# A change to a kernel

A Trainium2 kernel in raw Bass. Each change is traced through the code before it is run; then its result is given, and at the end why.

## The inputs

The reference program's inputs, by name, type and shape:

~~~text
x: float32 [6250, 128]
src: int32 [100000]
dst: int32 [100000]
edge_attr_16: float32 [100000, 16]
edge_type_8: int32 [100000]
edge_weight1: float32 [100000, 1]
L0_gnn_W_l: float32 [128, 128]
L0_gnn_b_l: float32 [128]
L0_gnn_W_r: float32 [128, 128]
L1_gnn_weight: float32 [8, 128, 128]
L1_gnn_bias: float32 [128]
L2_gnn_W: float32 [5, 256, 256]
L2_gnn_w_ih: float32 [768, 256]
L2_gnn_w_hh: float32 [768, 256]
L2_gnn_b_ih: float32 [768]
L2_gnn_b_hh: float32 [768]
L2_gnn_l0_w: float32 [256, 384]
L2_gnn_l0_b: float32 [256]
L2_gnn_l1_w: float32 [128, 256]
L2_gnn_l1_b: float32 [128]
L3_gnn_eW1: float32 [272, 128]
L3_gnn_eb1: float32 [128]
L3_gnn_eW2: float32 [128, 128]
L3_gnn_eb2: float32 [128]
L3_gnn_nW1: float32 [256, 128]
L3_gnn_nb1: float32 [128]
L3_gnn_nW2: float32 [128, 128]
L3_gnn_nb2: float32 [128]
~~~

## The kernel

This version passes the check below. Parts that the changes do not touch are left out, as marked.

~~~python
from contextlib import ExitStack
import concourse.bass as bass
from concourse import mybir
F32 = mybir.dt.float32
I32 = mybir.dt.int32
ALU = mybir.AluOpType
ACT = mybir.ActivationFunctionType
AX = mybir.AxisListType
D = 128
LANES = 125
TILES = 50
NODES = LANES * TILES
PAIRS = TILES // 2
PAIR = 2 * LANES
EDGE_COLS = 800
RELS = 8
ATTR = 16
HALF = 4
RING = 8
G_HALVES = 4
G_RING = G_HALVES * HALF
SLOT = 128
CHUNKS = -(-((LANES * EDGE_COLS + TILES * (SLOT - 1)) // SLOT) // (8 * HALF)) * 8 * HALF
TURNS = CHUNKS // G_RING
DEEP = 8
FETCH = 4
# ... lines 27 to 29 left out
REC2 = 2 + ATTR
STATE = 2 * D
# ... lines 32 to 34 left out
class Steps:
    def __init__(self, eng, sem, start=0):
        self.eng, self.sem, self.done = eng, sem, start
    def __call__(self, ins):
        ins.then_inc(self.sem, 1)
        self.done = self.done + 1
        self.eng.wait_ge(self.sem, self.done)
def semaphores(nc, c):
# ... lines 43 to 46 left out
    def sem(name):
        made.append(nc.alloc_semaphore(name))
        return made[-1]
    c.callback(clear)
    return sem
def tables(nc, c):
    def dram(name, shape, dt=F32):
        return nc.dram_tensor(f"{name}_table", shape, dt, kind="Internal").ap()
# ... lines 55 to 60 stand in the diff
        rel=dram("rel", (NODES * RELS, D)),
        state=dram("state", (NODES, STATE)),
        xcol=dram("xcol", (NODES, D)),
    )
def constants(nc, K):
    with ExitStack() as c:
        sem = semaphores(nc, c)
# ... lines 68 to 72 left out
        def _(pool):
            pool.iota(iota_i[:], pattern=[[1, 128]], base=0, channel_multiplier=0).then_inc(made, 1)
            pool.iota(chunk_i[:], pattern=[[1, TILE_COLS]], base=0, channel_multiplier=TILE_COLS).then_inc(made, 1)
# ... lines 76 to 79 left out
            pool.affine_select(out=K["ident"][:], in_=K["ident"][:], compare_op=ALU.not_equal, fill=1.0,
                               base=0, pattern=[[-1, 128]], channel_multiplier=1).then_inc(made, 1)
            pool.affine_select(out=K["before"][:], in_=K["ones"][:], compare_op=ALU.is_gt, fill=0.0,
                               base=0, pattern=[[1, 128]], channel_multiplier=-1).then_inc(made, 1)
        @block.vector
        def _(dve):
            dve.wait_ge(made, 2)
            dve.tensor_copy(K["iota_row"][:], iota_i[:]).then_inc(cast, 1)
            dve.tensor_copy(K["chunk_no"][:], chunk_i[:]).then_inc(cast, 1)
def sort_edges(nc, K, T, scattered, src, dst, edge_attr, edge_type, edge_weight):
    with ExitStack() as c:
        def sb(name, shape, dt=F32):
# ... lines 92 to 97 stand in the diff
        bucket = sb("bucket", [L, C])
        lane = [sb("dst_lane", [L, C]), sb("src_lane", [L, C])]
# ... lines 100 to 109 stand in the diff
        chunks = sb("chunks", [128, TILES])
        chunks_end = sb("chunks_end", [128, TILES])
        base = sb("base", [L, TILES])
        over = sb("over", [128, TILE_COLS, TILES])
        tile_f = sb("tile_f", [128, TILE_COLS])
        tile_i = [sb("tile1_i", [128, TILE_COLS], I32), sb("tile2_i", [128, TILE_COLS], I32)]
# ... lines 116 to 122 stand in the diff
        step_s = sem("dve_step")
        hist_done, counted = sem("hist_done"), sem("counted")
        tile_done, tile_out = sem("tile_done"), sem("tile_out")
# ... lines 126 to 131 stand in the diff
        def _(sp):
            for t, a in ((key_i[0], dst), (key_i[1], src)):
# ... lines 134 to 140 stand in the diff
            sp.wait_ge(filled, 4)
            slots2 = T["slots2"].rearrange("(p e q) w -> p e (q w)", p=128, e=8)
            for e in range(8):
                sp.dma_start(slots2[:, e, :], fill2[:].rearrange("p q w -> p (q w)")).then_inc(filled_rows, 16)
            for k in range(2):
# ... lines 146 to 152 stand in the diff
            pool.wait_ge(filled, 1)
            pool.memset(K["rec"][:, :, 1:2], -1.0).then_inc(filled, 1)
            pool.memset(fill2[:], 0.0).then_inc(filled, 1)
# ... lines 156 to 203 stand in the diff
                pe.wait_ge(hist_done, k + 1)
                pe.matmul(count_ps[0:L, 0, 0:TILES], K["before"][0:L, 0:L], hist[:], start=True, stop=True)
                pe.matmul(count_ps[:, 1, 0:TILES], K["ones"][0:L, :], hist[:], start=True, stop=True)\
                    .then_inc(counted, 1)
        @block.vector
        def _(dve):
            step = Steps(dve, step_s)
            step(dve.memset(ones_c[:], 1.0))
# ... lines 212 to 218 stand in the diff
                step(dve.tensor_scalar(tmp_i[:], key[k][:], 1.0 / TILES, -0.49, ALU.mult, ALU.add))
                step(dve.tensor_copy(lane[k][:], tmp_i[:]))
                step(dve.scalar_tensor_tensor(bucket[:], lane[k][:], -float(TILES), key[k][:], ALU.mult, ALU.add))
                step(dve.tensor_single_scalar(tmp[:], bucket[:], 0.0, ALU.is_lt))
                step(dve.tensor_tensor(lane[k][:], lane[k][:], tmp[:], ALU.subtract))
                step(dve.scalar_tensor_tensor(bucket[:], tmp[:], float(TILES), bucket[:], ALU.mult, ALU.add))
# ... lines 225 to 227 left out
                at = step.done
                with dve.Fori(0, TILES) as t:
                    step.done = at + t
                    step(dve.tensor_scalar(tmp[:], bucket[:], K["iota_row"][0:L, bass.ds(t, 1)], 0.0,
                                           ALU.is_equal, ALU.add, accum_out=hist[:, bass.ds(t, 1)]))
# ... lines 233 to 239 left out
                step(dve.tensor_tensor(total[:], chunks_end[:], chunks[:], ALU.subtract))
                step(dve.tensor_scalar(total[:], total[:], float(SLOT), -1.0, ALU.mult, ALU.add))
                step(dve.tensor_tensor(base[:], total[0:L, :], count_ps[0:L, 0, 0:TILES], ALU.add))
                step(dve.tensor_tensor(
                    over[:], chunks_end[:, None, :].to_broadcast([128, TILE_COLS, TILES]),
                    K["chunk_no"][:, :, None].to_broadcast([128, TILE_COLS, TILES]), ALU.is_le))
# ... lines 246 to 269 stand in the diff
        block = c.enter_context(nc.Block())
        @block.sync
        def _(sp):
            sp.dma_start(K["rec"][:, 0:CHUNKS, :].rearrange("p q w -> p (q w)"),
                         T["slots1"].rearrange("(p q) w -> p (q w)", p=128)).then_inc(loaded, 16)
# ... lines 275 to 278 left out
class GatherSems:
    def __init__(self, make, row_in, name):
        self.name = name
        def sem(n):
            return make(f"{name}_{n}")
        self.idx_staged = sem("idx_staged")
        self.issued = sem("issued")
# ... lines 286 to 295 left out
def gather_sum(nc, K, S, rnd, table, word, width, by_row=False, weighted=False, count=False):
    NPS = 4
    onehot, rows, idx = K["onehot"], K["rows"], K["idx"]
# ... lines 299 to 301 left out
    with ExitStack() as c:
# ... lines 303 to 316 left out
        def _(pool):
            with pool.Fori(0, TURNS) as i:
                for r in range(G_RING):
                    if r % HALF == 0:
                        pool.wait_ge(S.idx_staged, (rnd * TURNS + i) * G_HALVES + (r // HALF + 1))
                        pool.sem_inc(S.issued, 1)
                    pool.indirect_dma_start(
                        out=rows[:, r, 0:width], out_offset=None, in_=table,
                        in_offset=bass.IndirectOffsetOnAxis(ap=idx[:, r:r + 1], axis=0)).then_inc(S.row_in[r // HALF], 16)
        @block.tensor
        def _(pe):
            pe.sem_inc(S.summed, G_RING)
            with pe.Fori(0, TURNS) as i:
                for r in range(G_RING):
                    if r % HALF == 0:
                        pe.wait_ge(S.onehot, rnd * (TURNS * G_HALVES + 1) + i * G_HALVES + (r // HALF + 1))
                        pe.wait_ge(S.row_in[r // HALF], (rnd * TURNS + i) * (16 * HALF) + 16 * HALF)
# ... lines 334 to 347 left out
        def _(dve):
# ... lines 349 to 352 left out
                        ins = dve.tensor_scalar(onehot[:, h, k, :], K["iota_row"][:, 0:LANES], slot[:, 1:2],
                                                slot[:, 3:4], ALU.is_equal, ALU.mult)
                else:
                    ins = dve.tensor_tensor(onehot[:, h], K["iota_row"][:, None, 0:LANES].to_broadcast([128, HALF, LANES]),
                                            rec[:, bass.ds(chunk, HALF), 1:2].to_broadcast([128, HALF, LANES]),
                                            ALU.is_equal)
# ... lines 359 to 364 left out
            dve.wait_ge(S.zeroed, rnd + (2 if count else 1))
# ... lines 366 to 391 left out
ROWS_A, ROWS_B = 0, TILES * D
# ... lines 393 to 417 left out
    def sb(n, shape, dt=F32):
        return c.enter_context(nc.sbuf_tensor(f"{name}_{n}", shape, dt))
    make = semaphores(nc, c)
    def sem(n):
        return make(f"{name}_{n}")
# ... lines 423 to 425 left out
def layer0_nodes(nc, K, T, x, w_l, b_l, w_r, rel_weight):
    c, sb, sem, bank = phase(nc, "l0")
    with c:
# ... lines 429 to 435 left out
        norm = Norm(sb, sem)
# ... lines 437 to 440 left out
        staged = sem("staged")
# ... lines 442 to 467 left out
        def _(pool):
            def stage(g):
                pool.tensor_copy(xs[:], xrows[:, bass.ds(g * 2, 2), :]).then_inc(staged, 1)
                pool.tensor_copy(aggs[:], agg[:, bass.ds(g * PAIR, PAIR)]).then_inc(staged, 1)
# ... lines 472 to 546 left out
        def _(dve):
# ... lines 548 to 550 left out
            at = step.done
# ... lines 552 to 576 left out
def layer1_nodes(nc, K, T, bias):
    c, sb, sem, bank = phase(nc, "l1")
    with c:
        bias_all = sb("bias_all", [LANES, D])
        y, x2 = sb("y", [LANES, 2, D]), sb("x2", [LANES, 2, D])
        norm = Norm(sb, sem)
# ... lines 583 to 585 left out
        tr_ok, tr_free = sem("tr_ok"), sem("tr_free")
        block = c.enter_context(nc.Block())
        sums = rows_of(K["agg"], ROWS_A)
        rows = rows_of(K["state"], ROWS_B)
# ... lines 590 to 616 left out
        def _(dve):
# ... lines 618 to 620 left out
            with dve.Fori(0, PAIRS) as g:
                step.done = g * (2 + LN_STEPS) + 1
                pair = bass.ds(g * 2, 2)
# ... lines 624 to 630 left out
def first_state(nc, K, T):
    c, sb, sem, bank = phase(nc, "fs")
    with c:
# ... lines 634 to 636 left out
        rows = rows_of(K["state"], ROWS_B)
        @block.sync
        def _(sp):
            state = T["state"].rearrange("(p t) w -> p t w", p=LANES)
# ... lines 641 to 648 left out
        def _(dve):
            dve.memset(zeros[:], 0.0).then_inc(cleared, 1)
            dve.wait_ge(stored, 16 * 7)
            dve.memset(K["state"][:, NODES:2 * NODES], 0.0).then_inc(cleared, 1)
def gated_weights(nc, K, w_ih, w_hh, b_ih, b_hh, l0_w, l1_w):
    c, sb, sem, bank = phase(nc, "gw")
    with c:
# ... lines 656 to 666 left out
        loaded, tr_ok, tr_used = sem("loaded"), sem("tr_ok"), sem("tr_used")
# ... lines 668 to 676 left out
        def _(pe):
            pe.wait_ge(loaded, 16 * 6)
            for n, (src, _) in enumerate(jobs):
                if n >= 2:
                    pe.wait_ge(tr_used, n - 1)
                pe.transpose(tr[n % 2][:, 0:128], src, K["ident"][:]).then_inc(tr_ok, 1)
        @block.scalar
        def _(act):
            for n, (_, dst) in enumerate(jobs):
                act.wait_ge(tr_ok, n + 1)
                act.copy(dst, tr[n % 2][:, 0:128]).then_inc(tr_used, 1)
# ... lines 688 to 693 left out
class WeightSems:
    def __init__(self, make):
        def sem(n):
            return make(f"cw_{n}")
        self.loaded, self.tr_ok, self.wt_ok, self.prod_ok = sem("loaded"), sem("tr_ok"), sem("wt_ok"), sem("prod_ok")
def combined_weight(nc, K, S, rnd, w):
    c, sb, sem, bank = phase(nc, "cw")
    with c:
# ... lines 702 to 712 left out
        def _(pe):
            pe.wait_ge(S.loaded, rnd * 16 + 16)
# ... lines 715 to 718 left out
            last.then_inc(S.tr_ok, 1)
            pe.wait_ge(S.wt_ok, rnd + 1)
# ... lines 721 to 727 left out
        def _(act):
            act.wait_ge(S.tr_ok, rnd + 1)
            act.copy(wt[:].rearrange("p m s -> p (m s)"), tr[:]).then_inc(S.wt_ok, 1)
            act.wait_ge(S.prod_ok, rnd + 1)
# ... lines 732 to 734 left out
        def _(dve):
            dve.wait_ge(S.prod_ok, rnd + 1)
            for s in range(2):
                dve.tensor_copy(K["w_comb"][:, s, N3:GATES], prod[2 * s + 1][:, 0:N3])
class GateSems:
    def __init__(self, make):
        def sem(n):
            return make(f"gru_{n}")
        self.r_ps, self.z_ps, self.n_ps, self.h_ps = sem("r_ps"), sem("z_ps"), sem("n_ps"), sem("h_ps")
# ... lines 744 to 756 stand in the diff
        w_comb, w_hh = K["w_comb"], K["w_hh_t"]
        base = rnd * PAIRS
        credit = rnd * (PAIRS + 1)
        def half(b, s):
            return b[:, s * PAIR:(s + 1) * PAIR]
        @block.tensor
        def _(pe):
            def gates(g, first):
                cols = bass.ds(g * PAIR, PAIR)
# ... lines 766 to 774 left out
                if not first:
                    pe.wait_ge(S.r_ok, base + g)
                product(r_b, 0, True, True).then_inc(S.r_ps, 1)
                if not first:
                    pe.wait_ge(S.t_ok, base + g)
                product(h_b, 2, False, True).then_inc(S.h_ps, 1)
                if not first:
                    pe.wait_ge(S.u_ok, base + g)
                product(n_b, 2, True, False).then_inc(S.n_ps, 1)
                if not first:
                    pe.wait_ge(S.z_ok, base + g)
                product(z_b, 1, True, True).then_inc(S.z_ps, 1)
            def rows(g):
                pe.wait_ge(S.new_ok, base + g + 1)
                pe.wait_ge(S.row_ok, credit + g + 1)
# ... lines 790 to 793 left out
                last.then_inc(S.tr_ok, 1)
            pe.sem_inc(S.tr_ok, 1)
# ... lines 796 to 801 left out
        def _(act):
            def gate(g):
                act.wait_ge(S.r_ps, base + g + 1)
                act.activation(gr[:, 0, :], half(r_b, 0), ACT.Sigmoid, bias=K["b_rz"][:, 0:1])
                act.activation(gr[:, 1, :], half(r_b, 1), ACT.Sigmoid, bias=K["b_rz"][:, 1:2]).then_inc(S.r_ok, 1)
                act.wait_ge(S.z_ps, base + g + 1)
                act.activation(gz[:, 0, :], half(z_b, 0), ACT.Sigmoid, bias=K["b_rz"][:, 2:3])
                act.activation(gz[:, 1, :], half(z_b, 1), ACT.Sigmoid, bias=K["b_rz"][:, 3:4]).then_inc(S.z_ok, 1)
                act.wait_ge(S.u_ok, base + g + 1)
                act.activation(ng[:, 0, :], u[:, 0, :], ACT.Tanh, bias=K["b_n"][:, 0, 0:1])
                act.activation(ng[:, 1, :], u[:, 1, :], ACT.Tanh, bias=K["b_n"][:, 0, 1:2]).then_inc(S.n_ok, 1)
            def rows(g):
                act.wait_ge(S.tr_ok, credit + g + 2)
                act.wait_ge(S.row_free, credit + g + 1)
                act.copy(row[:].rearrange("p j w -> p (j w)"), tr[0:LANES, :]).then_inc(S.row_ok, 1)
            act.sem_inc(S.row_ok, 1)
            gate(0)
            with act.Fori(0, PAIRS - 1) as g:
                act.wait_ge(S.new_ok, base + g + 1)
                gate(g + 1)
                rows(g)
            rows(PAIRS - 1)
        @block.vector
# ... lines 825 to 832 stand in the diff
                    last = dve.scalar_tensor_tensor(u[:, s, :], half(h_b, s), K["b_n"][:, 1, s:s + 1], gr[:, s, :],
                                                    ALU.add, ALU.mult)
                step(last)
                dve.sem_inc(S.t_ok, 1)
                dve.wait_ge(S.n_ps, base + g + 1)
                step(dve.tensor_tensor(u[:], u[:], n_b[:, 0:2 * PAIR].rearrange("p (s n) -> p s n", s=2), ALU.add))
# ... lines 839 to 858 stand in the diff
                sp.wait_ge(S.row_ok, credit + g + 2)
                sp.dma_start(table[:, bass.ds(g * 2, 2), :], row[:]).then_inc(S.stored, 16)
                sp.wait_ge(S.stored, (base + g) * 16 + 16)
                sp.sem_inc(S.row_free, 1)
def layer2_nodes(nc, K, T, l0_b, l1_b, e_w1, e_b1):
    c, sb, sem, bank = phase(nc, "l2")
    with c:
# ... lines 866 to 872 left out
        norm = Norm(sb, sem)
        xt_ps, hid_ps, y_ps, x3t_ps, proj_ps = (bank(n) for n in ("xt_ps", "hid_ps", "y_ps", "x3t_ps", "proj_ps"))
        loaded, staged, step_s = sem("loaded"), sem("staged"), sem("step")
# ... lines 876 to 880 left out
        rows, source_rows = rows_of(K["agg"], ROWS_A), rows_of(K["agg"], ROWS_B)
        state = transposed(K["state"], 2)
        LOADED = 16 * 6
        @block.sync
        def _(sp):
            sp.dma_start(rows, T["x2"].rearrange("(p t) f -> p t f", p=LANES)).then_inc(loaded, 16)
# ... lines 887 to 900 left out
        def _(pool):
            def stage(g):
                pool.tensor_copy(xs[:], rows[:, bass.ds(g * 2, 2), :]).then_inc(staged, 1)
# ... lines 904 to 906 left out
            with pool.Fori(0, PAIRS - 1) as g:
# ... lines 908 to 910 left out
                pool.tensor_copy(rows[:, bass.ds(g * 2, 2), :], x3[:]).then_inc(x3_kept, 1)
            pool.wait_ge(x3_ok, PAIRS)
            pool.tensor_copy(rows[:, TILES - 2:TILES, :], x3[:]).then_inc(x3_kept, 1)
        @block.tensor
        def _(pe):
            def front(g):
                pe.wait_ge(staged, g + 1)
# ... lines 918 to 1006 left out
def edge_mlp(nc, K, T, row_in, e_w1, e_w2, e_b2):
    c, sb, sem, bank = phase(nc, "l3")
    with c:
# ... lines 1010 to 1025 left out
        idx_ok, issued, onehot_ok = sem("idx_ok"), sem("issued"), sem("onehot_ok")
        tr_ps_ok, tr_ok = sem("tr_ps_ok"), sem("tr_ok")
# ... lines 1028 to 1049 left out
        def wait_slots(eng, i, off):
            turn = off // DEEP if i is None else i + off // DEEP
            eng.wait_ge(slots_in[off % DEEP], turn * 16 + 16)
        @block.sync
        def _(sp):
# ... lines 1055 to 1060 left out
            table = T["slots2"].rearrange("(p q) w -> p q w", p=128)
# ... lines 1062 to 1072 left out
        def _(pool):
            with pool.Fori(0, HALVES // FETCH) as i:
                for q in range(FETCH):
                    pool.wait_ge(idx_ok, i * FETCH + (q + 1))
                    pool.sem_inc(issued, 1)
                    for k in range(HALF):
                        r = q * HALF + k
                        pool.indirect_dma_start(
                            out=gathered[:, q, k * D:(k + 1) * D], out_offset=None, in_=T["xcol"],
                            in_offset=bass.IndirectOffsetOnAxis(ap=idx[:, r:r + 1], axis=0)).then_inc(row_in[q], 16)
        @block.tensor
        def _(pe):
            def step(i, off):
                if exists(i, off + 1):
                    q = (off + 1) % DEEP
                    wait_half(pe, onehot_ok, i, off + 1)
                    wait_half(pe, tr_ok, i, off)
                    for k in range(HALF):
                        pe.transpose(onehot_ps[0:LANES, k * SLOT:(k + 1) * SLOT], onehot[:, q, k, :], K["ident"][:])
                    pe.transpose(slots_ps[0:HALF * REC2, 0:SLOT], slots[:, q].rearrange("p k w -> p (k w)"), K["ident"][:])\
                        .then_inc(tr_ps_ok, 1)
                if exists(i, off):
                    tiles = tiles_of(nc, pe, K["tile2"], number(i, off))
                    wait_half(pe, tr_ok, i, off)
                    wait_half(pe, pre1_ok, i, off - 1)
                    pe.matmul(hid_ps[:], slots_t[:, off % 2, :], w_attr[:], start=True, stop=False)
                    for k, tile in enumerate(tiles):
                        last = pe.matmul(hid_ps[:, k * D:(k + 1) * D],
                                         onehot_t[:, off % 2, k * SLOT:(k + 1) * SLOT],
                                         source_rows[:, bass.ds(tile, 1), :].rearrange("p a f -> p (a f)"),
                                         start=False, stop=(k == HALF - 1))
                    last.then_inc(hid_ps_ok, 1)
                if exists(i, off - 1):
                    wait_half(pe, hid_ok, i, off - 1)
                    wait_half(pe, hid_t_ok, i, off - 2)
                    for k in range(HALF):
                        last = pe.transpose(hid_t_ps[:, k * SLOT:(k + 1) * SLOT],
                                            hid[:, (off - 1) % 2, k * D:(k + 1) * D], K["ident"][:])
                    last.then_inc(hid_t_ps_ok, 1)
                if exists(i, off - 2):
                    wait_half(pe, hid_t_ok, i, off - 2)
                    wait_half(pe, pre2_ok, i, off - 3)
                    for k in range(HALF):
                        last = pe.matmul(msg_ps[:, k * D:(k + 1) * D],
                                         hid_t[:, off % 2, k * SLOT:(k + 1) * SLOT], w2[:], start=True, stop=True)
                    last.then_inc(msg_ps_ok, 1)
                if exists(i, off - 3):
                    wait_half(pe, msg_ok, i, off - 3)
                    if i is not None or off - 4 >= 0:
                        pe.wait_ge(added, number(i, off - 3) * HALF)
                    for k in range(HALF):
                        last = pe.matmul(sum_ps[:, k * LANES:(k + 1) * LANES],
                                         msg[:, (off - 3) % 2, k * D:(k + 1) * D], onehot[:, (off - 3) % DEEP, k, :],
                                         start=True, stop=True)
                    last.then_inc(sum_ok, 1)
# ... lines 1128 to 1131 left out
            def step(i, off):
                if exists(i, off + 1):
                    b = (off + 1) % 2
                    wait_half(act, tr_ps_ok, i, off + 1)
                    wait_half(act, hid_ps_ok, i, off - 1)
                    act.copy(onehot_t[:, b, :], onehot_ps[0:LANES, :])
                    act.copy(slots_t[:, b, :], slots_ps[0:HALF * REC2, 0:SLOT]).then_inc(tr_ok, 1)
                if exists(i, off - 1):
                    wait_half(act, hid_t_ps_ok, i, off - 1)
                    wait_half(act, msg_ps_ok, i, off - 3)
                    act.copy(hid_t[:, (off - 1) % 2, :], hid_t_ps[:]).then_inc(hid_t_ok, 1)
                if exists(i, off):
                    wait_half(act, pre1_ok, i, off)
                    wait_half(act, hid_t_ps_ok, i, off - 2)
                    act.activation(hid[:, off % 2, :], pre1[:], ACT.Silu).then_inc(hid_ok, 1)
                if exists(i, off + 3):
                    q = (off + 3) % FETCH
                    wait_slots(act, i, off + 3)
                    wait_half(act, pre1_ok, i, off - 1)
                    act.copy(idx[:, q * HALF:(q + 1) * HALF], slots[:, (off + 3) % DEEP, :, 0]).then_inc(idx_ok, 1)
                if exists(i, off - 2):
                    wait_half(act, pre2_ok, i, off - 2)
                    wait_half(act, sum_ok, i, off - 4)
                    act.activation(msg[:, off % 2, :], pre2[:], ACT.Silu).then_inc(msg_ok, 1)
            run(act, step)
        @block.vector
        def _(dve):
            def step(i, off):
                tiles = tiles_of(nc, dve, K["tile2"], number(i, off - 3)) if exists(i, off - 3) else []
                if exists(i, off + 2):
                    q = (off + 2) % DEEP
                    wait_slots(dve, i, off + 2)
                    wait_half(dve, sum_ok, i, off + 2 - DEEP)
                    dve.tensor_tensor(onehot[:, q], K["iota_row"][:, None, 0:LANES].to_broadcast([128, HALF, LANES]),
                                      slots[:, q, :, 1:2].to_broadcast([128, HALF, LANES]), ALU.is_equal)\
                        .then_inc(onehot_ok, 1)
                if exists(i, off):
                    wait_half(dve, hid_ps_ok, i, off)
                    turn = off // FETCH if i is None else i * (DEEP // FETCH) + off // FETCH
                    dve.wait_ge(row_in[off % FETCH], turn * (16 * HALF) + 16 * HALF)
                    wait_half(dve, hid_ok, i, off - 1)
                    dve.tensor_tensor(pre1[:], hid_ps[:], gathered[:, off % FETCH, :], ALU.add).then_inc(pre1_ok, 1)
                if exists(i, off - 2):
                    wait_half(dve, msg_ps_ok, i, off - 2)
                    wait_half(dve, msg_ok, i, off - 3)
                    dve.tensor_tensor(pre2[:].rearrange("p (k f) -> p k f", k=HALF),
                                      msg_ps[:].rearrange("p (k f) -> p k f", k=HALF),
                                      b2[:, None, :].to_broadcast([128, HALF, D]), ALU.add).then_inc(pre2_ok, 1)
                if exists(i, off - 3):
                    wait_half(dve, sum_ok, i, off - 3)
                    for k, tile in enumerate(tiles):
                        if i is not None or (off - 3) * HALF + k > 0:
                            dve.wait_ge(added, number(i, off - 3) * HALF + k)
                        a = sums[:, bass.ds(tile * LANES, LANES)]
                        dve.tensor_tensor(a, a, sum_ps[:, k * LANES:(k + 1) * LANES], ALU.add).then_inc(added, 1)
# ... lines 1187 to 1191 left out
def layer3_nodes(nc, K, T, n_w1, n_b1, n_w2, n_b2, out):
    c, sb, sem, bank = phase(nc, "l4")
    with c:
# ... lines 1195 to 1202 left out
        PARTS = 5
        xt_ps, hid_ps, y_ps = bank("xt_ps"), bank("hid_ps"), bank("y_ps")
        loaded, staged, step_s = sem("loaded"), sem("staged"), sem("step")
        xt_ps_ok, xt_ok, hid_ps_ok, hid_ok, y_ps_ok, y_used = (
            sem("xt_ps_ok"), sem("xt_ok"), sem("hid_ps_ok"), sem("hid_ok"), sem("y_ps_ok"), sem("y_used"))
        var_ok, std_ok, part_ok, stored, passed = (sem("var_ok"), sem("std_ok"), sem("part_ok"), sem("stored"),
                                                   sem("passed"))
        block = c.enter_context(nc.Block())
        rows = rows_of(K["agg"], ROWS_A)
        sums = K["state"]
        @block.sync
        def _(sp):
# ... lines 1215 to 1219 left out
            for q in range(PARTS):
                t = slice(q * TILES // PARTS, (q + 1) * TILES // PARTS)
                sp.wait_ge(part_ok, q + 1)
                sp.dma_start(out.rearrange("(p t) f -> p t f", p=LANES)[:, t, :], rows[:, t, :]).then_inc(stored, 16)
            sp.wait_ge(stored, 16 * PARTS)
        @block.gpsimd
        def _(pool):
            pool.sem_inc(y_kept, 1)
            pool.tensor_copy(xs[:], rows[:, 0:2, :]).then_inc(staged, 1)
            with pool.Fori(0, PAIRS - 1) as g:
                pool.wait_ge(hid_ps_ok, g + 1)
                pool.tensor_copy(xs[:], rows[:, bass.ds(g * 2 + 2, 2), :]).then_inc(staged, 1)
                pool.wait_ge(y_ok, g + 1)
                pool.tensor_copy(rows[:, bass.ds(g * 2, 2), :], y[:]).then_inc(y_kept, 1)
            pool.wait_ge(y_ok, PAIRS)
            pool.tensor_copy(rows[:, TILES - 2:TILES, :], y[:]).then_inc(y_kept, 1)
        @block.tensor
        def _(pe):
            def front(g):
                pe.wait_ge(staged, g + 1)
# ... lines 1240 to 1261 left out
        def _(act):
            act.wait_ge(loaded, 80)
            act.sem_inc(hid_ok, 1)
            with act.Fori(0, PAIRS) as g:
                act.wait_ge(xt_ps_ok, g + 1)
                act.copy(xt[:], xt_ps[:, 0:PAIR]).then_inc(xt_ok, 1)
                act.wait_ge(hid_ps_ok, g + 1)
                act.wait_ge(y_ps_ok, g + 1)
                act.activation(hid[:], hid_ps[:, 0:PAIR], ACT.Silu, bias=b1[:]).then_inc(hid_ok, 1)
# ... lines 1271 to 1273 left out
        def _(dve):
# ... lines 1275 to 1277 left out
            with dve.Fori(0, PAIRS) as g:
# ... lines 1279 to 1289 left out
                dve.sem_inc(passed, 1)
# ... lines 1291 to 1294 left out
            dve.wait_ge(var_kept, PAIRS)
            dve.wait_ge(y_kept, PAIRS + 1)
# ... lines 1297 to 1305 left out
def gnn(nc, x, src, dst, edge_attr_16, edge_type_8, edge_weight1, L0_gnn_W_l, L0_gnn_b_l, L0_gnn_W_r,
# ... lines 1307 to 1309 left out
    with ExitStack() as c:
        K = {}
        def buffers(*specs):
            for name, shape, *dt in specs:
                K[name] = c.enter_context(nc.sbuf_tensor(name, shape, *(dt or [F32])))
        T = tables(nc, c)
        buffers(("ident", [128, 128]), ("iota_row", [128, 128]), ("ones", [128, 128]), ("before", [128, 128]),
                ("chunk_no", [128, TILE_COLS]), ("eps", [128, 1]), ("rec", [128, PAD_CHUNKS, REC1]),
                ("tile1", [1, CHUNKS], I32), ("tile2", [1, CHUNKS], I32))
# ... lines 1319 to 1325 stand in the diff
            def scoped(*specs):
                for name, shape, *dt in specs:
                    K[name] = g.enter_context(nc.sbuf_tensor(name, shape, *(dt or [F32])))
            scoped(("onehot", [128, G_HALVES, HALF, LANES]), ("rows", [128, G_RING, STATE]),
                   ("idx", [128, G_RING], I32))
            with ExitStack() as q:
                K["cnt"] = q.enter_context(nc.sbuf_tensor("cnt", [LANES, TILES], F32))
                gather_sum(nc, K, GatherSems(semaphores(nc, q), sems("g0_row_in", G_HALVES), "g0"), 0, x, 0, D, count=True)
                layer0_nodes(nc, K, T, x, L0_gnn_W_l, L0_gnn_b_l, L0_gnn_W_r, L1_gnn_weight)
            with ExitStack() as q:
                gather_sum(nc, K, GatherSems(semaphores(nc, q), sems("g1_row_in", G_HALVES), "g1"), 0, T["rel"], 2, D, by_row=True, weighted=True)
                layer1_nodes(nc, K, T, L1_gnn_bias)
                first_state(nc, K, T)
            scoped(("w_ih_t", [128, 2, GATES]), ("w_hh_t", [128, 2, GATES]), ("w_comb", [128, 2, GATES]),
# ... lines 1340 to 1350 stand in the diff
_INS = ["x", "src", "dst", "edge_attr_16", "edge_type_8", "edge_weight1", "L0_gnn_W_l", "L0_gnn_b_l", "L0_gnn_W_r",
        "L1_gnn_weight", "L1_gnn_bias", "L2_gnn_W", "L2_gnn_w_ih", "L2_gnn_w_hh", "L2_gnn_b_ih", "L2_gnn_b_hh",
        "L2_gnn_l0_w", "L2_gnn_l0_b", "L2_gnn_l1_w", "L2_gnn_l1_b", "L3_gnn_eW1", "L3_gnn_eb1", "L3_gnn_eW2",
        "L3_gnn_eb2", "L3_gnn_nW1", "L3_gnn_nb1", "L3_gnn_nW2", "L3_gnn_nb2"]
_OUTS = [((NODES, D), "float32")]
# ... lines 1356 to 1366 left out
    for i, (shape, dtype) in enumerate(_OUTS):
# ... lines 1368 to 1373 left out
~~~

## The check

Each version is built for the chip and then run in the instruction-level simulator with its race detector on. The run must end, and the outputs must be finite and agree with the reference within bounds. A version can fail by a data race, a semaphore race, a deadlock, NaN or inf, wrong values, a read of memory that it has not written, or a refusal by the build. The simulator fills memory that was never written with NaN and refuses most reads of bytes that still belong to an earlier tile.

## Change 1, to the kernel above

~~~diff
--- before.py
+++ after.py
@@ -55,6 +55,8 @@
     return dict(
         slots1=dram("slots1", (SLOT * CHUNKS, REC1)),
         slots2=dram("slots2", (SLOT * CHUNKS, REC2)),
+        edges2=dram("edges2", (LANES * EDGE_COLS, REC2)),
+        rows2=dram("rows2", (LANES * EDGE_COLS,), I32),
         tile_of_chunk1=dram("tile_of_chunk1", (SLOT * TILE_COLS,), I32),
         tile_of_chunk2=dram("tile_of_chunk2", (SLOT * TILE_COLS,), I32),
         x2=dram("x2", (NODES, D)),
@@ -92,6 +94,7 @@
             return c.enter_context(nc.sbuf_tensor(name, shape, dt))
         sem = semaphores(nc, c)
         L, C = LANES, EDGE_COLS
+        PARTS = 4
         key_i = [sb("dst_i", [L, C], I32), sb("src_i", [L, C], I32)]
         type_i = sb("type_i", [L, C], I32)
         key = [sb("dst_f", [L, C]), sb("src_f", [L, C])]
@@ -100,10 +103,13 @@
         row = [sb("dst_row", [L, C]), sb("src_row", [L, C])]
         tmp = sb("tmp", [L, C])
         tmp_i = sb("tmp_i", [L, C], I32)
+        rank, slot_i = sb("rank", [L, C]), sb("slot_i", [L, C], I32)
         ones_c = sb("ones_c", [L, C])
         norm = sb("norm", [L, C])
         rel_row = sb("rel_row", [L, C])
-        attr = sb("attr", [L, C * ATTR])
+        rec2 = sb("rec2", [L, C, REC2])
+        attr = sb("attr", [L, C // PARTS, ATTR])
+        rows2_i = sb("rows2_i", [L, C], I32)
         hist = sb("hist", [L, TILES])
         total = sb("total", [128, TILES])
         total_i = sb("total_i", [128, TILES], I32)
@@ -116,7 +122,6 @@
         fill2 = sb("fill2", [128, CHUNKS // 8, REC2])
         row_stage = sb("row_stage", [L, RING], I32)
         rec1_stage = sb("rec1_stage", [L, RING, REC1])
-        rec2_stage = sb("rec2_stage", [L, RING, REC2])
         count_ps = c.enter_context(nc.psum_tensor("count_ps", [128, 2, 256], F32))
         keys_in, rest_in = sem("keys_in"), sem("rest_in")
         filled, filled_rows = sem("filled"), sem("filled_rows")
@@ -126,6 +131,7 @@
         rows_done = sem("rows_done")
         staged, stage_step = sem("staged"), sem("stage_step")
         issued, passed = sem("issued"), sem("passed")
+        attr_in, attr_used, rec2_ok, rec2_out = sem("attr_in"), sem("attr_used"), sem("rec2_ok"), sem("rec2_out")
         block = c.enter_context(nc.Block())
         SC_TURNS = EDGE_COLS // RING
         @block.sync
@@ -134,7 +140,11 @@
                 sp.dma_start(t[:], a.rearrange("(p c) -> p c", p=L)).then_inc(keys_in, 16)
             sp.dma_start(type_i[:], edge_type.rearrange("(p c) -> p c", p=L)).then_inc(rest_in, 16)
             sp.dma_start(norm[:], edge_weight.rearrange("(p c) o -> p (c o)", p=L)).then_inc(rest_in, 16)
-            sp.dma_start(attr[:], edge_attr.rearrange("(p c) k -> p (c k)", p=L)).then_inc(rest_in, 16)
+            for q in range(PARTS):
+                if q > 0:
+                    sp.wait_ge(attr_used, q)
+                sp.dma_start(attr[:], edge_attr.rearrange("(p c) k -> p c k", p=L)
+                             [:, q * C // PARTS:(q + 1) * C // PARTS, :]).then_inc(attr_in, 16)
             sp.wait_ge(filled, 2)
             sp.dma_start(T["slots1"].rearrange("(p q) w -> p (q w)", p=128),
                          K["rec"][:, 0:CHUNKS, :].rearrange("p q w -> p (q w)")).then_inc(filled_rows, 16)
@@ -146,7 +156,12 @@
                 sp.wait_ge(tile_done, k + 1)
                 sp.dma_start(T[f"tile_of_chunk{k + 1}"].rearrange("(p j) -> p j", p=128), tile_i[k][:])\
                     .then_inc(tile_out, 16)
+            sp.wait_ge(attr_used, PARTS)
+            sp.wait_ge(rec2_ok, 3)
+            sp.dma_start(T["edges2"].rearrange("(p c) w -> p c w", p=L), rec2[:]).then_inc(rec2_out, 16)
+            sp.dma_start(T["rows2"].rearrange("(p c) -> p c", p=L), rows2_i[:]).then_inc(rec2_out, 16)
             sp.wait_ge(tile_out, 32)
+            sp.wait_ge(rec2_out, 32)
         @block.gpsimd
         def _(pool):
             pool.memset(K["rec"][:], 0.0).then_inc(filled, 1)
@@ -156,48 +171,40 @@
             pool.wait_ge(filled, 3)
             pool.memset(fill2[:, :, 1:2], -1.0).then_inc(filled, 1)
             pool.wait_ge(filled_rows, 16 * 9)
-            for k, (table, stage) in enumerate(((T["slots1"], rec1_stage), (T["slots2"], rec2_stage))):
-                with pool.Fori(0, SC_TURNS) as i:
-                    for r in range(RING):
-                        if r % HALF == 0:
-                            pool.wait_ge(staged, i * 2 + (k * SC_TURNS * 2 + r // HALF + 1))
-                            pool.sem_inc(issued, 1)
-                        pool.indirect_dma_start(
-                            out=table, out_offset=bass.IndirectOffsetOnAxis(ap=row_stage[:, r:r + 1], axis=0),
-                            in_=stage[:, r, :], in_offset=None).then_inc(scattered[k][r], 16)
-            for k in range(2):
+            with pool.Fori(0, SC_TURNS) as i:
                 for r in range(RING):
-                    pool.wait_ge(scattered[k][r], 16 * SC_TURNS)
+                    if r % HALF == 0:
+                        pool.wait_ge(staged, i * 2 + (r // HALF + 1))
+                        pool.sem_inc(issued, 1)
+                    pool.indirect_dma_start(
+                        out=T["slots1"], out_offset=bass.IndirectOffsetOnAxis(ap=row_stage[:, r:r + 1], axis=0),
+                        in_=rec1_stage[:, r, :], in_offset=None).then_inc(scattered[r // HALF], 16)
+            for h in range(2):
+                pool.wait_ge(scattered[h], 16 * HALF * SC_TURNS)
         @block.scalar
         def _(act):
-            def stage(k, i, h, first):
+            def stage(i, h, first):
                 s = slice(h * HALF, h * HALF + HALF)
                 cols = bass.ds(i * RING + h * HALF, HALF)
-                if first and k == 1:
-                    for r in range(h * HALF, h * HALF + HALF):
-                        act.wait_ge(scattered[0][r], 16 * SC_TURNS)
                 if not first:
-                    for r in range(h * HALF, h * HALF + HALF):
-                        act.wait_ge(scattered[k][r], i * 16)
-                act.copy(row_stage[:, s], row[k][:, cols]).then_inc(stage_step, 1)
-                if k == 0:
-                    for w, t in enumerate((key[1], lane[0], rel_row)):
-                        act.copy(rec1_stage[:, s, w], t[:, cols]).then_inc(stage_step, 1)
-                    act.copy(rec1_stage[:, s, 3], norm[:, cols]).then_inc(staged, 1)
-                else:
-                    for w, t in enumerate((key[0], lane[1])):
-                        act.copy(rec2_stage[:, s, w], t[:, cols]).then_inc(stage_step, 1)
-                    act.copy(rec2_stage[:, s, 2:REC2],
-                             attr[:, bass.ds((i * RING + h * HALF) * ATTR, HALF * ATTR)]
-                             .rearrange("p (c k) -> p c k", k=ATTR)).then_inc(staged, 1)
-            act.wait_ge(rest_in, 48)
-            for k in range(2):
-                act.wait_ge(rows_done, k + 1)
-                for h in range(2):
-                    stage(k, 0, h, True)
-                with act.Fori(1, SC_TURNS) as i:
+                    act.wait_ge(scattered[h], i * (16 * HALF))
+                act.copy(row_stage[:, s], row[0][:, cols]).then_inc(stage_step, 1)
+                for w, t in enumerate((key[1], lane[0], rel_row)):
+                    act.copy(rec1_stage[:, s, w], t[:, cols]).then_inc(stage_step, 1)
+                act.copy(rec1_stage[:, s, 3], norm[:, cols]).then_inc(staged, 1)
+            for q in range(PARTS):
+                act.wait_ge(attr_in, 16 * (q + 1))
+                act.copy(rec2[:, q * C // PARTS:(q + 1) * C // PARTS, 2:REC2], attr[:]).then_inc(attr_used, 1)
+            act.wait_ge(rest_in, 32)
+            act.wait_ge(rows_done, 1)
+            for h in range(2):
+                stage(0, h, True)
+            for q in range(PARTS):
+                act.wait_ge(rows_done, q + 1)
+                act.sem_inc(passed, 1)
+                with act.Fori(max(1, q * SC_TURNS // PARTS), (q + 1) * SC_TURNS // PARTS) as i:
                     for h in range(2):
-                        stage(k, i, h, False)
+                        stage(i, h, False)
         @block.tensor
         def _(pe):
             for k in range(2):
@@ -212,7 +219,7 @@
             dve.wait_ge(keys_in, 32)
             step(dve.tensor_copy(key[0][:], key_i[0][:]))
             step(dve.tensor_copy(key[1][:], key_i[1][:]))
-            dve.wait_ge(rest_in, 48)
+            dve.wait_ge(rest_in, 32)
             step(dve.tensor_copy(tmp[:], type_i[:]))
             step(dve.scalar_tensor_tensor(rel_row[:], key[1][:], float(RELS), tmp[:], ALU.mult, ALU.add))
             for k in range(2):
@@ -246,24 +253,32 @@
                 step(dve.tensor_reduce(tile_f[:], over[:], AX.X, ALU.add))
                 step(dve.tensor_single_scalar(tile_i[k][:], tile_f[:], float(TILES - 1), ALU.min))
                 dve.sem_inc(tile_done, 1)
-                at = step.done
-                with dve.Fori(0, TILES) as t:
-                    step.done = at + t * 3
-                    step(dve.tensor_scalar(tmp[:], bucket[:], K["iota_row"][0:L, bass.ds(t, 1)], None, ALU.is_equal))
-                    step(dve.tensor_tensor_scan(norm_free(key_i[0]), ones_c[:], tmp[:],
-                                                base[:, bass.ds(t, 1)], ALU.mult, ALU.add))
-                    dve.sem_inc(passed, 1)
-                    step(dve.copy_predicated(row[k][:], tmp[:].bitcast(I32), norm_free(key_i[0])))
-                step.done = at + TILES * 3
-                step(dve.tensor_copy(tmp_i[:], row[k][:]))
-                step(dve.tensor_scalar(key_i[0][:], tmp_i[:], 7, None, ALU.arith_shift_right))
-                step(dve.tensor_scalar(tmp_i[:], tmp_i[:], SLOT - 1, None, ALU.bitwise_and))
-                step(dve.tensor_copy(bucket[:], key_i[0][:]))
-                step(dve.tensor_copy(tmp[:], tmp_i[:]))
-                step(dve.scalar_tensor_tensor(row[k][:], tmp[:], float(CHUNKS), bucket[:], ALU.mult, ALU.add))
-                dve.sem_inc(rows_done, 1)
-def norm_free(t):
-    return t[:].bitcast(F32)
+                parts = PARTS if k == 0 else 1
+                for q in range(parts):
+                    cols = slice(q * C // parts, (q + 1) * C // parts)
+                    at = step.done
+                    with dve.Fori(0, TILES) as t:
+                        step.done = at + t * 4
+                        step(dve.tensor_scalar(tmp[:, cols], bucket[:, cols], K["iota_row"][0:L, bass.ds(t, 1)],
+                                               None, ALU.is_equal))
+                        step(dve.tensor_tensor_scan(rank[:, cols], ones_c[:, cols], tmp[:, cols],
+                                                    base[:, bass.ds(t, 1)], ALU.mult, ALU.add))
+                        dve.sem_inc(passed, 1)
+                        step(dve.copy_predicated(row[k][:, cols], tmp[:, cols].bitcast(I32), rank[:, cols]))
+                        dve.sem_inc(passed, 1)
+                        step(dve.tensor_copy(base[:, bass.ds(t, 1)], rank[:, cols.stop - 1:cols.stop]))
+                    step.done = at + TILES * 4
+                    step(dve.tensor_copy(tmp_i[:, cols], row[k][:, cols]))
+                    step(dve.tensor_scalar(slot_i[:, cols], tmp_i[:, cols], 7, None, ALU.arith_shift_right))
+                    step(dve.tensor_scalar(tmp_i[:, cols], tmp_i[:, cols], SLOT - 1, None, ALU.bitwise_and))
+                    step(dve.tensor_copy(rank[:, cols], slot_i[:, cols]))
+                    step(dve.tensor_copy(tmp[:, cols], tmp_i[:, cols]))
+                    step(dve.scalar_tensor_tensor(row[k][:, cols], tmp[:, cols], float(CHUNKS), rank[:, cols],
+                                                  ALU.mult, ALU.add))
+                    dve.sem_inc(rows_done, 1)
+            dve.tensor_copy(rec2[:, :, 0], key[0][:]).then_inc(rec2_ok, 1)
+            dve.tensor_copy(rec2[:, :, 1], lane[1][:]).then_inc(rec2_ok, 1)
+            dve.tensor_copy(rows2_i[:], row[1][:]).then_inc(rec2_ok, 1)
 def load_slots(nc, K, T):
     with ExitStack() as c:
         loaded = semaphores(nc, c)("slots_loaded")
@@ -744,13 +759,21 @@
         self.r_ok, self.z_ok = sem("r_ok"), sem("z_ok")
         self.t_ok, self.u_ok, self.n_ok = sem("t_ok"), sem("u_ok"), sem("n_ok")
         self.step, self.new_ok = sem("step"), sem("new_ok")
-        self.kept, self.tr_ok, self.row_ok = sem("kept"), sem("tr_ok"), sem("row_ok")
+        self.tr_ok, self.row_ok = sem("tr_ok"), sem("row_ok")
         self.row_free, self.stored = sem("row_free"), sem("stored")
-def gated_update(nc, K, T, S, rnd):
+        self.edges_in, self.staged, self.issued = sem("edges_in"), sem("staged"), sem("issued")
+def gated_update(nc, K, T, S, scattered, rnd, rounds):
+    cols = EDGE_COLS // rounds
+    turns = cols // RING
+    assert cols * rounds == EDGE_COLS and turns * RING == cols
     c, sb, sem, bank = phase(nc, "gru")
     with c:
         gr, gz, u, ng, dd, new = (sb(n, [128, 2, PAIR]) for n in ("gr", "gz", "u", "ng", "dd", "new"))
         row = sb("row", [LANES, 2, STATE])
+        targets = sb("targets", [LANES, cols], I32)
+        target_stage, edge_stage = sb("target_stage", [LANES, RING], I32), sb("edge_stage", [LANES, RING, REC2])
+        edges = K["rows"][0:LANES].rearrange("p r w -> p (r w)")[:, 0:cols * REC2]\
+            .rearrange("p (c w) -> p c w", w=REC2)
         r_b, z_b, n_b, h_b, tr = (bank(n) for n in ("r", "z", "n", "h", "tr"))
         block = c.enter_context(nc.Block())
         state, agg = transposed(K["state"], 2), transposed(K["agg"], 2)
@@ -825,8 +848,8 @@
         def _(dve):
             step = Steps(dve, S.step)
             with dve.Fori(0, PAIRS) as g:
-                step.done = (base + g) * 5
-                cols = bass.ds(g * PAIR, PAIR)
+                step.done = (base + g) * 6
+                pair = bass.ds(g * PAIR, PAIR)
                 dve.wait_ge(S.r_ok, base + g + 1)
                 dve.wait_ge(S.h_ps, base + g + 1)
                 for s in range(2):
@@ -839,20 +862,43 @@
                 dve.sem_inc(S.u_ok, 1)
                 dve.wait_ge(S.n_ok, base + g + 1)
                 dve.wait_ge(S.z_ok, base + g + 1)
-                step(dve.tensor_tensor(dd[:], state[:, :, cols], ng[:], ALU.subtract))
+                step(dve.tensor_tensor(dd[:], state[:, :, pair], ng[:], ALU.subtract))
                 step(dve.tensor_tensor(dd[:], dd[:], gz[:], ALU.mult))
-                dve.wait_ge(S.kept, credit + g + 1)
                 dve.wait_ge(S.tr_ok, credit + g + 1)
                 step(dve.tensor_tensor(new[:], dd[:], ng[:], ALU.add))
                 dve.sem_inc(S.new_ok, 1)
+                step(dve.tensor_copy(state[:, :, pair], new[:]))
         @block.gpsimd
         def _(pool):
-            pool.sem_inc(S.kept, 1)
-            with pool.Fori(0, PAIRS) as g:
-                pool.wait_ge(S.new_ok, base + g + 1)
-                pool.tensor_copy(state[:, :, bass.ds(g * PAIR, PAIR)], new[:]).then_inc(S.kept, 1)
+            def turn(i, first):
+                for h in range(2):
+                    stage = slice(h * HALF, h * HALF + HALF)
+                    at = bass.ds(i * RING + h * HALF, HALF)
+                    if not first:
+                        pool.wait_ge(scattered[h], (rnd * turns + i) * (16 * HALF))
+                    pool.tensor_copy(target_stage[:, stage], targets[:, at]).then_inc(S.staged, 1)
+                    pool.tensor_copy(edge_stage[:, stage, :], edges[:, at, :]).then_inc(S.staged, 1)
+                    pool.wait_ge(S.staged, (rnd * turns + i) * 4 + (2 * h + 2))
+                    pool.sem_inc(S.issued, 1)
+                    for r in range(h * HALF, h * HALF + HALF):
+                        pool.indirect_dma_start(
+                            out=T["slots2"],
+                            out_offset=bass.IndirectOffsetOnAxis(ap=target_stage[:, r:r + 1], axis=0),
+                            in_=edge_stage[:, r, :], in_offset=None).then_inc(scattered[h], 16)
+            pool.wait_ge(S.edges_in, rnd * 32 + 32)
+            pool.sem_inc(S.issued, 1)
+            turn(0, True)
+            with pool.Fori(1, turns) as i:
+                turn(i, False)
+            for h in range(2):
+                pool.wait_ge(scattered[h], (rnd + 1) * (turns * 16 * HALF))
+            pool.sem_inc(S.issued, 1)
         @block.sync
         def _(sp):
+            part = bass.ds(rnd * cols, cols)
+            sp.dma_start(targets[:], T["rows2"].rearrange("(p c) -> p c", p=LANES)[:, part]).then_inc(S.edges_in, 16)
+            sp.dma_start(edges, T["edges2"].rearrange("(p c) w -> p c w", p=LANES)[:, part, :])\
+                .then_inc(S.edges_in, 16)
             table = T["state"].rearrange("(p t) w -> p t w", p=LANES)
             sp.sem_inc(S.row_free, 1)
             with sp.Fori(0, PAIRS) as g:
@@ -1319,7 +1365,7 @@
         constants(nc, K)
         def sems(name, n):
             return [c.enter_context(nc.semaphore(f"{name}{r}")) for r in range(n)]
-        sort_edges(nc, K, T, [sems("scattered1_", RING), sems("scattered2_", RING)], src, dst, edge_attr_16, edge_type_8, edge_weight1)
+        sort_edges(nc, K, T, sems("scattered1_", 2), src, dst, edge_attr_16, edge_type_8, edge_weight1)
         load_slots(nc, K, T)
         buffers(("agg", [128, 2 * TILES * D]), ("state", [128, 2 * TILES * D]))
         with ExitStack() as g:
@@ -1340,11 +1386,13 @@
                    ("l0_t", [128, 3, 256]), ("l1_t", [128, 2, D]), ("b_rz", [128, 4]), ("b_n", [128, 2, 2]))
             gated_weights(nc, K, L2_gnn_w_ih, L2_gnn_w_hh, L2_gnn_b_ih, L2_gnn_b_hh, L2_gnn_l0_w, L2_gnn_l1_w)
             with ExitStack() as q:
+                rounds = L2_gnn_W.shape[0]
+                scattered = sems("scattered2_", 2)
                 gather_s, weight_s, gate_s = GatherSems(semaphores(nc, q), sems("g2_row_in", G_HALVES), "g2"), WeightSems(semaphores(nc, q)), GateSems(semaphores(nc, q))
-                with nc.Fori(0, L2_gnn_W.shape[0]) as rnd:
+                with nc.Fori(0, rounds) as rnd:
                     combined_weight(nc, K, weight_s, rnd, L2_gnn_W)
                     gather_sum(nc, K, gather_s, rnd, T["state"], 0, STATE)
-                    gated_update(nc, K, T, gate_s, rnd)
+                    gated_update(nc, K, T, gate_s, scattered, rnd, rounds)
             layer2_nodes(nc, K, T, L2_gnn_l0_b, L2_gnn_l1_b, L3_gnn_eW1, L3_gnn_eb1)
         edge_mlp(nc, K, T, sems("edge_row_in", FETCH), L3_gnn_eW1, L3_gnn_eW2, L3_gnn_eb2)
         layer3_nodes(nc, K, T, L3_gnn_nW1, L3_gnn_nb1, L3_gnn_nW2, L3_gnn_nb2, out)
~~~

### Trace

1. The hunks, in order.
 - `tables`: new DRAM tables `edges2` (100000 x 18, F32) and `rows2` (100000, I32).
 - `sort_edges` buffers: `PARTS = 4`, new `rank`, `slot_i`, `rec2`, `rows2_i`, a smaller `attr`; `rec2_stage` removed; semaphores `attr_in`, `attr_used`, `rec2_ok`, `rec2_out` added.
 - SP: `attr` loaded in four parts; `edges2` and `rows2` stored at the end.
 - Pool and ACT: only `slots1` is scattered, on two semaphores instead of eight.
 - DVE: ranking of `k == 0` in four column parts with a carry through `base`; `norm_free` removed; the three `rec2_ok` copies.
 - `GateSems` and `gated_update`: `kept` removed; DVE writes `state`; Pool scatters a share of `slots2` each round from `targets` and from `edges`, a view of `K["rows"]`.
 - `gnn`: `scattered` lists, `rounds`, and the new call.

2. Tables and space. `CHUNKS` is 832: (100000 + 6350)/128 rounds down to 830, then up to a multiple of 32. Growth in `sort_edges` per partition is 57600 (`rec2`) + 12800 (`attr`) + 9600 (`rank`, `slot_i`, `rows2_i`) − 51200 − 576 = 28224 bytes. The printed edge buffers come to about 138 KB with `fill2` and `over`, and the constants and `rec` add some 22 KB; `agg` and `state` are allocated only later. The Trainium skill on SBUF gives about 208 KiB usable on trn2, so there is ample room.

3. The `attr` pipeline. SP issues part 0, then before part q runs `sp.wait_ge(attr_used, q)`. ACT waits `attr_in, 16 * (q + 1)` and copies with `.then_inc(attr_used, 1)`. Trip 0: 16, copy, used = 1. Trip 1: DMA allowed at 1, full at 32. Trip 3: DMA allowed at 3, full at 64. Can two in-flight DMAs fill one wait? No: the next load starts only after the copy that followed the full count. The single buffer is also protected against overwrite. ACT needs nothing else before these copies, so SP cannot block on them. `rest_in` now gets two DMAs, and both waiters ask for 32.

4. `rec2` has two writers: ACT writes words 2 to 17, DVE writes words 0 and 1. Is that a race? Nothing makes DVE wait on ACT, but no byte is common to the two access patterns. SP waits `attr_used, PARTS` and `rec2_ok, 3` before storing, so every word is written first. The three DVE copies read `key[0]`, `lane[1]` and `row[1]`, whose producers were waited on through `step`. Two store DMAs share `rec2_out`, and the only wait is the full 32.

5. The DVE ranking. Each trip has four `step` calls: compare, scan, `copy_predicated`, carry copy; `step.done = at + t * 4` and `at + TILES * 4` agree. Part 0 covers columns 0 to 199; for tile t the scan starts at `base[t]` and its last element, `rank[:, 199:200]`, is written to `base[t]`. Part 1 starts its scan there, and so on to column 799. That equals the uncut scan.
 Does the tail of a part destroy an input of the next part? Formerly `bucket` was overwritten; now `rank[:, cols]` and `slot_i` take those values, so `bucket` survives. `key_i[0]` is no longer scratch, and `rank` is fully written by a scan before it is read. Each column has exactly one bucket, so 50 predicated copies write all of `row[k][:, cols]`.
 For `k == 1`, `parts` is 1, and `base` and `bucket` are recomputed.

6. ACT staging against that. `rows_done` rises by `dve.sem_inc` after the last step was waited on: 1 to 4 for the parts of k = 0, then 5. ACT for part q waits q + 1 and runs turns 1–24, 25–49, 50–74, 75–99 (`SC_TURNS` is 100). Turn 25 reads columns 200 to 207, the start of part 1; turn 99 ends at 799. Turn 0 is staged after `rows_done` 1. While DVE writes `row[0]` for later columns, ACT reads earlier ones: disjoint ranges. DVE at k = 1 writes `lane[1]`, `row[1]`, `tmp`, `bucket`; ACT reads `key[1]`, `lane[0]`, `rel_row`, `norm`, `row[0]`. The unprinted lines in that loop settle nothing further.

7. The shared scatter semaphores. Four DMAs in each half each add 16, so 64 per turn; ACT waits `scattered[h], i * (16 * HALF)`. At i = 1 it wants 64. Could a later DMA's partial count stand in for an earlier one's? The Trainium skill on DMA warns of exactly that when transfers share a semaphore. Turn i's DMAs on half h are issued only after ACT staged turn i, which it does only at i*64, so every issued increment is required. `staged` is 2 per turn, matched by `i * 2 + (r // HALF + 1)`. The end wait is 6400 per half. ACT and DVE both bump `passed`, but no printed line waits on it.

8. The `slots2` zero fill. Pool still waits `filled_rows, 16 * 9` in `sort_edges`, so the fill landed long before any scatter in `gated_update`. The one printed consumer of the table is `edge_mlp`, after all rounds.

9. The round split. With R rounds, `cols` is 800/R. `edges` needs `cols * 18` words of the 4096 in `rows`: R = 4 gives 3600, R = 5 gives 2880. R = 2 would need 7200 and not fit; the asserts also demand a multiple of 8 columns. `L2_gnn_W.shape[0]` is 5 in the list of inputs, so `cols` is 160 and both conditions hold. `edges` is filled after the gather's phase: `rows` was last read by PE in `gather_sum`, whose block ends first, and the next gather comes after this block.

10. The Pool turn. `edges_in` is waited for at `rnd * 32 + 32`, both DMAs in full. Per turn there are four `staged` increments; waits are `(rnd*turns+i)*4 + 2` and `+ 4`. With turns = 20, round 1, turn 0: 82 and 84. Reuse of a stage half waits `(rnd * turns + i) * 64`; round 1, turn 1 wants 1344 = 21*64, exactly what is issued. Turn 0 needs no wait because the previous round ended on `(rnd + 1) * (turns * 64)`. The copies are SBUF to SBUF, legal for Pool, and the wait on `staged` stands between copy and DMA. Target rows below 106496 are exact even through fp32.

11. Removing `kept`. Its waiter, the DVE line before `new`, goes with it. `new` at pair g + 1 overwrites what the `state` copy of pair g read; that copy is inside `step`, so it is complete. PE's use is covered by `dve.wait_ge(S.tr_ok, credit + g + 1)`. Steps per pair: u, sum, subtract, multiply, new, copy: six, matching `(base + g) * 6`.
 Does the copy overwrite `state` columns PE still reads? `z_ps` is the last product of `gates(g)`, ACT's `z_ok` follows it, and DVE waited `z_ok` before `dd`. Closed. PE's `cols` is local, DVE's became `pair`, and SP and Pool see the integer.

12. Weighing. No order, count, byte or operand fault was found. What remains is how the new dynamic slices build. The riskiest new access is the reuse of `K["rows"]` as `edges` and of the two stage halves; it is closed by `pool.wait_ge(S.edges_in, rnd * 32 + 32)` and the cumulative `scattered[h]` waits. The forecast is a pass.

Verdict before the run: it passes the check (chance of passing: 80 in 100).

### Result

The version passed the check.

## Why change 1 passed

A near version failed with a data race:

~~~text
RaceCondition: Single-core race (core 0)
READ(rec2) without proper synchronization with prior op WRITE(rec2) which is Activation instruction #4, but this READ is only synchronized with Activation instructions through #3. The current op is SDMA packets on HWDGE queue of SP (qSPDynamicHW) engines 0,1,2,3,4 (#19 on engine 0).
Prior Instruction I-188 : ACT TensorCopy wait:S[attr_in]>=64 out=[dt.float32@rec2_set+10802:[[14400, 125], [18, 200], [1, 16]]] in=[dt.float32@attr_set:[[3200, 125], [1, 3200]]]  update:S[attr_used]++1
[cut]
~~~

From that version to this one:

~~~diff
--- before.py
+++ after.py
@@ -157,5 +157,6 @@
                 sp.dma_start(T[f"tile_of_chunk{k + 1}"].rearrange("(p j) -> p j", p=128), tile_i[k][:])\
                     .then_inc(tile_out, 16)
-            sp.wait_ge(rec2_ok, PARTS + 3)
+            sp.wait_ge(attr_used, PARTS)
+            sp.wait_ge(rec2_ok, 3)
             sp.dma_start(T["edges2"].rearrange("(p c) w -> p c w", p=L), rec2[:]).then_inc(rec2_out, 16)
             sp.dma_start(T["rows2"].rearrange("(p c) -> p c", p=L), rows2_i[:]).then_inc(rec2_out, 16)
@@ -195,5 +196,4 @@
                 act.wait_ge(attr_in, 16 * (q + 1))
                 act.copy(rec2[:, q * C // PARTS:(q + 1) * C // PARTS, 2:REC2], attr[:]).then_inc(attr_used, 1)
-            act.sem_inc(rec2_ok, PARTS)
             act.wait_ge(rest_in, 32)
             act.wait_ge(rows_done, 1)
@@ -266,4 +266,5 @@
                         dve.sem_inc(passed, 1)
                         step(dve.copy_predicated(row[k][:, cols], tmp[:, cols].bitcast(I32), rank[:, cols]))
+                        dve.sem_inc(passed, 1)
                         step(dve.tensor_copy(base[:, bass.ds(t, 1)], rank[:, cols.stop - 1:cols.stop]))
                     step.done = at + TILES * 4
~~~

The easiest place to break was the store of `rec2`, which has two producing engines: ACT copies words 2 to 17 in four parts, and DVE copies words 0 and 1. SP stores the whole buffer to `edges2`. Two lines keep this right: `sp.wait_ge(attr_used, PARTS)` and `sp.wait_ge(rec2_ok, 3)`. `attr_used` is raised by each ACT copy itself, through `.then_inc(attr_used, 1)`, so the value 4 means that all four copies have completed.

The near version took ACT's share from `act.sem_inc(rec2_ok, PARTS)`, a separate instruction after the loop, and SP waited for `PARTS + 3`. The message names the pair: the store's READ of `rec2` against I-188, the ACT copy waiting on `attr_in` at 64, which is the last part. It says the read was synchronized only through Activation instruction #3. SP's own earlier waits on `attr_used` reach 3, which fits that.

The rule is on the Trainium skill's PSUM page: a sequencer-only increment waits for prior instructions to be dispatched, not completed, so the increment belongs on the producing instruction. The message agrees.

The diff also adds a second `dve.sem_inc(passed, 1)`. The message shown does not concern it.

On a chip. No chip run of this version is shown, and a pass in the simulator leaves that open.

The trace in hindsight. The forecast was right. Step 4 decided it: it named the two writers and closed on `attr_used, PARTS` and `rec2_ok, 3`. It did not say why `attr_used` is a true completion signal while a separate `sem_inc` after the copies would not be; step 3 quotes the attached `.then_inc(attr_used, 1)`.

Step 7's "no printed line waits on it" was used to pass over `passed`, whose role it left unexplained.

Recounted and holding: 28224 bytes of growth, `CHUNKS` 832, 6400 per half, round 1 waits 82, 84 and 1344 at 20 turns.

Step 9 rested on the round count, 5 by the shape of `L2_gnn_W`. The pass settles that the asserts and the `edges` view held for the count used.

Step 12 put the most risk on `K["rows"]` and the stage halves, but the near version failed at the `rec2` store. The `edges_in` wait that step 12 cites shows only that the load has landed; what keeps that load off `rows` while PE still reads them is the end of the gather's block, which step 9 gives.

To carry over. When a buffer filled by an engine is handed to a DMA in the same block, check that the semaphore the DMA waits on shows the last write completed: for example, that it is raised by the last writing instruction itself, by a later compute instruction of that engine (as `staged` is for `row_stage`) or by a drain, or by a `sem_inc` issued only after the engine has drained or has waited for such an increment, as `tile_done` is after `step`. A bare `sem_inc` issued after the write is not enough.
